# A change to a kernel

A Trainium2 kernel in raw Bass. Each change is traced through the code before it is run; then its result is given, and at the end why.

## The inputs

From the reference program:

~~~python
kernel_name = 'mk_xattn_ffn_d4_seqx_r8_530e8c'
~~~

The reference program's inputs, by name, type and shape:

~~~text
x: float32 [4, 256, 256]
itok_BxS_13_99985: int32 [4, 256]
ctx_2048: float32 [4, 256, 256]
L0_ffn_w1: float32 [682, 256]
L0_ffn_w3: float32 [682, 256]
L0_ffn_w2: float32 [256, 682]
L1_xattn_w: float32 [256]
L1_xattn_u: float32 [256]
L1_ffn_gate_weight: float32 [64, 256]
L1_ffn_inv_mapping: int32 [8, 8]
L1_ffn_mask_up_W: float32 [8, 256, 8]
L1_ffn_gate_W: float32 [8, 176, 256]
L1_ffn_gate_qa: float32 [8, 8, 8, 256]
L1_ffn_gate_qb: float32 [8, 8, 176, 8]
L1_ffn_gate_scale: float32 [8, 176]
L1_ffn_up_W: float32 [8, 176, 256]
L1_ffn_up_qa: float32 [8, 8, 8, 256]
L1_ffn_up_qb: float32 [8, 8, 176, 8]
L1_ffn_up_scale: float32 [8, 176]
L1_ffn_down_W: float32 [8, 256, 176]
L1_ffn_down_qa: float32 [8, 8, 8, 176]
L1_ffn_down_qb: float32 [8, 8, 256, 8]
L1_ffn_down_scale: float32 [8, 256]
L1_ffn_sh_gate_W: float32 [352, 256]
L1_ffn_sh_up_W: float32 [352, 256]
L1_ffn_sh_down_W: float32 [256, 352]
L2_xattn_Wq: float32 [256, 256]
L2_xattn_bq: float32 [256]
L2_xattn_Wkv: float32 [256, 512]
L2_xattn_bkv: float32 [512]
L2_xattn_Wp: float32 [256, 256]
L2_xattn_bp: float32 [256]
L2_ffn_w1: float32 [704, 256]
L2_ffn_w2: float32 [704, 256]
L2_ffn_w3: float32 [256, 704]
L3_xattn_Wq: float32 [256, 256]
L3_xattn_Wg: float32 [256, 256]
L3_xattn_bg: float32 [256]
L3_xattn_Wkv: float32 [512, 256]
L3_xattn_Wo: float32 [256, 256]
L3_ffn_gate_w: float32 [1024, 256]
L3_ffn_up_w: float32 [1024, 256]
L3_ffn_down_w: float32 [256, 1024]
~~~

## The kernel

This version passes the check below. Parts that the changes do not touch are left out, as marked.

~~~python
from contextlib import ExitStack
import math
import concourse.bass as bass
from concourse import mybir
ALU = mybir.AluOpType
ACT = mybir.ActivationFunctionType
AX = mybir.AxisListType
F32 = mybir.dt.float32
BF16 = mybir.dt.bfloat16
I32 = mybir.dt.int32
I16 = mybir.dt.int16
F32R = mybir.dt.float32r
P = 128
D = 256
KC = D // P
BATCH = 4
SEQ = 256
TOK = BATCH * SEQ
TT = TOK // P
HALF = 512
# ... lines 21 to 32 left out
HEADS = 16
HD = D // HEADS
# ... lines 35 to 43 left out
def build(nc, a, out, stop=None):
# ... lines 45 to 48 left out
    with ExitStack() as ctx:
        def sb(name, shape, dt=F32):
            return ctx.enter_context(nc.sbuf_tensor(name, shape, dt))
        def sem(name):
            return ctx.enter_context(nc.semaphore(name))
        ps = ctx.enter_context(nc.psum_tensor("ps", [P, 8, 512], F32))
# ... lines 55 to 57 left out
        sq = sb("sq", [P, KC, HALF])
# ... lines 59 to 65 left out
        ident_b = sb("ident_b", [P, P], BF16)
# ... lines 67 to 168 left out
        rt = dict(mx=c([TT]), sum=c([TT]), e=c([TT, NE]), sc=c([TT, NE + 2]), top=c([TT, 8]),
                  mr=c([TT, NE + 2]), wd=c([TT, NE]), wdT=c([TOK]), fl=c([TT, NE]), fm=c([TT, NE]),
                  gmx=c([TT * NF]), gt=c([TT, GATES]))
        moe = dict(xe=xc[:, 0], s=xc[:, 1], h=sq[:, 0, :], pack=sq[:, 1, :], wr=act_buf[:, :, :], sr=hid_buf[:, :, :],
# ... lines 173 to 176 left out
        q3 = c([TT, HEADS, 3, HD], BF16)
        k3 = c([TT, HEADS, 3, HD], BF16)
        k_end = c.at / 256
        q_s = c([HEADS, TOK], BF16)
        k_s = c([HEADS, TOK], BF16)
        v_tok = c([TT, D], BF16)
        q_tok = c([TT, D])
        k_tok = c([TT, D])
# ... lines 185 to 191 stand in the diff
        wq2 = c2([KC, D])
        bq_row = c2([D], parts=1)
        bk_row = c2([D], parts=1)
        wp2 = hid_buf[:, 1, :].rearrange("p (k n) -> p k n", k=KC)
        assert c.at / 256 <= late_at
# ... lines 197 to 202 stand in the diff
        wt_l2 = [c([KC, H2], F32R), c([KC, H2], F32R), c([6, D], F32R)]
        lx_nat = [c([KC, D]), c([KC, D]), c([KC, D]), c([4, D])]
        lx_t = [c([KC, D]), c([KC, D]), c([KC, D]), c([KC, 2 * D])]
        c3 = Cut(c.at / 256)
        xn_parts["l2"] = [c3([KC, TOK], F32R) for _ in range(2)]
        hid_parts["l2"] = c3([3, 2, HALF], F32R)
        assert c3.at / 256 <= late_at
        kf = c([TT, D])
# ... lines 211 to 233 left out
        dve_step, act_step, pool_step = sem("dve_step"), sem("act_step"), sem("pool_step")
        const_ready = sem("const_ready")
        load = {n: sem("load_" + n) for n in ("ctx", "x", "tid", "l0", "l1", "mu", "wku", "inv", "moe0", "moe1",
                                               "l2w", "l2x", "l2", "l3x", "bg", "l3")}
        turned, evac_act, evac_dve = sem("turned"), sem("evac_act"), sem("evac_dve")
        weights_fixed = sem("weights_fixed")
        x_ready = sem("x_ready")
        ln_mean, ln_xc, ln_sq, ln_var, ln_sd, ln_diag, ln_rows, xn_ready = (sem(n) for n in (
            "ln_mean", "ln_xc", "ln_sq", "ln_var", "ln_sd", "ln_diag", "ln_rows", "xn_ready"))
        hid_ready, act_ready, gated, hid_used, y_ready = (sem(n) for n in (
            "hid_ready", "act_ready", "gated", "hid_used", "y_ready"))
        xn_high, xn_low, hid_high, hid_low = (sem(n) for n in ("xn_high", "xn_low", "hid_high", "hid_low"))
        tern_part, tern_sum = sem("tern_part"), sem("tern_sum")
        mx_step = sem("mx_step")
        exp_in, exp_out = sem("exp_in"), sem("exp_out")
        wk_o, wk_e2, wk_p, wk_num = (sem(n) for n in ("wk_o", "wk_e2", "wk_p", "wk_num"))
        rt_logits, rt_wd, rt_wdt, rt_wdt_sb, rt_flat, rt_gt, rt_gatest, rt_gates_sb = (sem(n) for n in (
            "rt_logits", "rt_wd", "rt_wdt", "rt_wdt_sb", "rt_flat", "rt_gt", "rt_gatest", "rt_gates_sb"))
        moe_masked, moe_fixed, moe_turn_a, moe_turn_d, moe_ev_act, moe_ev_dve, slots_clear = (sem(n) for n in (
            "moe_masked", "moe_fixed", "moe_turn_a", "moe_turn_d", "moe_ev_act", "moe_ev_dve", "slots_clear"))
        moe_xh, moe_xl, moe_high = sem("moe_xh"), sem("moe_xl"), sem("moe_high")
        (moe_mu, moe_wrm, moe_srm, moe_xe, moe_wr, moe_sr, moe_a, moe_aw, moe_h, moe_s, moe_sm, moe_hg, moe_ad,
         moe_awd, moe_y, moe_x) = (sem(n) for n in (
             "moe_mu", "moe_wrm", "moe_srm", "moe_xe", "moe_wr", "moe_sr", "moe_a", "moe_aw", "moe_h", "moe_s",
             "moe_sm", "moe_hg", "moe_ad", "moe_awd", "moe_y", "moe_x"))
# ... lines 259 to 267 stand in the diff
            "lx_kv", "lx_min_r", "lx_exp_r", "lx_kf", "lx_v", "lx_sum", "lx_bd"))
        lx_qg, lx_qmin_r, lx_act, lx_qf, lx_att, lx_or, lx_x = (sem(n) for n in (
            "lx_qg", "lx_qmin_r", "lx_act", "lx_qf", "lx_att", "lx_or", "lx_x"))
        xt_turned, xt_copied, xq_ready, xq_turned, xq_copied = (sem(n) for n in (
            "xt_turned", "xt_copied", "xq_ready", "xq_turned", "xq_copied"))
        res_copied = sem("res_copied")
        m_gu, m_act, m_mul, m_h, m_ht, m_htc, m_o, m_res = (sem(n) for n in (
            "m_gu", "m_act", "m_mul", "m_h", "m_ht", "m_htc", "m_o", "m_res"))
        stored = [sem("stored_even"), sem("stored_odd")]
        groups = []
        def turn_in(rows, nat, dst, wait, fixed):
# ... lines 279 to 285 left out
            for r0, ws in todo:
                turns = [(P, w, k * 256 + j * P, nat[0:w, r0 // P + j, k * P:(k + 1) * P])
                         for k in range(KC) for j, w in enumerate(ws)]
                n = sum(ws)
# ... lines 290 to 335 left out
        def copied(g):
            n = sum(d == by_dve[g] for d in by_dve[0:g + 1])
# ... lines 338 to 359 left out
        def copy_out(eng, name, dve, part=None):
            for g in part_of(name, part):
# ... lines 362 to 364 left out
                for dst, m, col, step, n in groups[g][1]:
# ... lines 366 to 369 left out
                    else:
                        last = eng.activation(dst, src, ACT.Copy)
# ... lines 372 to 396 left out
        def ln_steps(n):
            if n < 6:
                return dict(mean=0, xc=0, sq=1, var=1, sd=2, diag=2, rows=2, xn=2, parts=2)
            if n == 6:
                return dict(mean=1, xc=1, sq=2, var=2, sd=3, diag=3, rows=4, xn=5, parts=5)
            return dict(mean=1, xc=1, sq=2, var=3, sd=4, diag=4, rows=5, xn=6, parts=7)
        def head_by_dve(n):
# ... lines 404 to 416 stand in the diff
            sp.dma_start(x_nat, a["x"].rearrange("b (c p) d -> p (b c) d", p=P)).then_inc(load["x"], 16)
            sp.dma_start(ctx_nat, a["ctx_2048"].rearrange("b (c p) d -> p (b c) d", p=P)).then_inc(load["ctx"], 16)
            sp.dma_start(tid, a["itok_BxS_13_99985"].rearrange("b s -> (b s)").partition_broadcast(P)
                         ).then_inc(load["tid"], 16)
            def rows_in(dst, src, s):
                full = src.shape[0] // P
                sp.dma_start(dst[:, 0:full, :], src[0:full * P, :].rearrange("(c p) d -> p c d", p=P)).then_inc(s, 16)
                if src.shape[0] % P:
                    sp.dma_start(dst[0:src.shape[0] % P, full, :], src[full * P:, :]).then_inc(s, 16)
# ... lines 426 to 429 left out
            sp.dma_start(gw_nat[0:NE, :], a["L1_ffn_gate_weight"]).then_inc(load["mu"], 16)
            for k in range(KC):
                sp.dma_start(mu_nat[:, k], a["L1_ffn_mask_up_W"][:, k * P:(k + 1) * P, :].rearrange("f p k -> p f k")
                             ).then_inc(load["mu"], 16)
            sp.dma_start(inv_row[0:NE], a["L1_ffn_inv_mapping"].rearrange("f k -> (f k)").partition_broadcast(NE)
# ... lines 435 to 439 left out
            def load_slot(f, s):
                b = slots[s]
                done = load[f"moe{s}"]
                f1 = bass.ds(f, 1)
                def go(dst, src, columns=False):
                    sp.dma_start(dst, src, allow_slow_non_contiguous=columns).then_inc(done, 16)
# ... lines 446 to 468 left out
            sp.wait_ge(x_ready, 2 * LN["wkv"] + 2)
            for n, d in (("L1_xattn_w", wk["w"]), ("L1_xattn_u", wk["u"])):
                sp.dma_start(d, a[n].rearrange("(k p) -> p k", p=P),
                             allow_slow_non_contiguous=True).then_inc(load["wku"], 16)
            sp.wait_ge(slots_clear, 1)
            load_slot(0, 0)
            load_slot(1, 1)
            with sp.Fori(1, NF // 2) as pair:
                for s in range(2):
                    sp.wait_ge(moe_turn_a, pair * 4 + (2 * s - 2))
                    sp.wait_ge(moe_turn_d, pair * 4 + (2 * s - 2))
                    load_slot(pair * 2 + s, s)
            sp.wait_ge(moe_x, 2 * NF + 1)
            bkv = a["L2_xattn_bkv"]
            for d, w in ((wkv2, a["L2_xattn_Wkv"]), (wq2, a["L2_xattn_Wq"])):
                sp.dma_start(d, w.rearrange("(k p) n -> p k n", p=P)).then_inc(load["l2w"], 16)
            sp.dma_start(bq_row, a["L2_xattn_bq"].unsqueeze(0)).then_inc(load["l2w"], 16)
            sp.dma_start(bk_row, bkv[0:D].unsqueeze(0)).then_inc(load["l2w"], 16)
            sp.wait_ge(x_ready, 2 * LN["l2x"] + 2)
            sp.dma_start(wp2, a["L2_xattn_Wp"].rearrange("(k p) n -> p k n", p=P)).then_inc(load["l2x"], 16)
            sp.dma_start(att_small["bvp"], bkv[D:2 * D].rearrange("(k p) -> p k", p=P),
# ... lines 490 to 495 stand in the diff
            sp.dma_start(bg, a["L3_xattn_bg"].rearrange("(k p) -> p k", p=P),
                             allow_slow_non_contiguous=True).then_inc(load["bg"], 16)
            rows = out.rearrange("b (c p) d -> (b c) p d", p=P)
            for t in range(TT):
                sp.wait_ge(m_res, t + 1)
                sp.dma_start(rows[t], res[:, t % 2, :]).then_inc(stored[t % 2], 16)
            for s in stored:
                sp.wait_ge(s, 16 * TT // 2)
        @block.gpsimd
        def _(pool):
# ... lines 506 to 516 left out
            step(pool.tensor_copy(ident_b[:, :], ident[:, :]))
            pool.sem_inc(const_ready, 1)
            hm = head_mask[:, :].rearrange("p (a b) -> p a b", a=P // HD)
            on = ones[:, :].rearrange("p (a b) -> p a b", a=P // HD)
            step(pool.affine_select(out=hm, in_=on, compare_op=ALU.is_ge, fill=0.0, base=0,
                                    pattern=[[-HD, P // HD], [0, HD]], channel_multiplier=1))
            step(pool.affine_select(out=hm, in_=hm, compare_op=ALU.is_ge, fill=0.0, base=HD - 1,
                                    pattern=[[HD, P // HD], [0, HD]], channel_multiplier=-1))
# ... lines 525 to 544 left out
            pool.sem_inc(const_ready, 1)
# ... lines 546 to 551 left out
            pool.sem_inc(slots_clear, 1)
# ... lines 553 to 564 left out
        def _(pe):
            def mm(o, l, r, start, stop):
                return pe.matmul(o, l, r, start=start, stop=stop)
            def ln_mean_of(name, h):
# ... lines 569 to 573 left out
                for k in range(KC):
                    last = mm(ps[:, ln_bank(name, h), :], mean_w[:, :], x_t[:, k, tok(h)], k == 0, k == KC - 1)
                last.then_inc(ln_mean, 1)
            def ln_var_of(name, h):
# ... lines 578 to 581 left out
                for j in range(4):
                    for k in range(KC):
                        last = mm(ps[:, ln_bank(name, h) + 1, j:j + 1], sq[:, k, j * P:(j + 1) * P], mean_w[:, 0:1],
                                  k == 0, k == KC - 1)
                last.then_inc(ln_var, 1)
            def ln_rows_of(name, h):
                pe.wait_ge(ln_diag, 2 * LN[name] + h + 1)
                mm(ps[:, ln_bank(name, h) + 1, :], ones[:, :], rsd_diag[:, :, :].rearrange("p a b -> p (a b)"), True,
# ... lines 590 to 644 left out
            def ternary(n):
# ... lines 646 to 648 left out
                mm(ps[:, 7, 0:6], ones[:, :], tern_s[n - 1][:, 0:6], True, True).then_inc(tern_sum, 1)
# ... lines 650 to 727 left out
            def correction(f, s, h):
# ... lines 729 to 736 left out
                mm(ps[:, 7, :], rep_r[0:GATES, :], g[1], False, True).then_inc(moe_wrm, 1)
# ... lines 738 to 745 left out
                mm(ps[:, 7, :], sc_rep_r[0:GATES, :], g[1], False, True).then_inc(moe_srm, 1)
            def in_parts(o, w, h, start, stop):
                m = w.shape[2] // KC
                for k in range(KC):
                    for i, j in ((0, 0), (0, 1), (1, 0)):
                        last = mm(o, w[:, i, k * m:(k + 1) * m], moe["xe_parts"][:, h, j, k, :],
# ... lines 752 to 760 left out
            def inner(f, s, h, last_expert):
# ... lines 762 to 773 left out
                mm(ps[:, 2, :], b["qbT"][0:64, :], aw[0:64, :], False, True).then_inc(moe_h, 1)
                mm(ps[:, 3, :], b["qbT"][64:128, :], aw[64:128, :], False, True).then_inc(moe_h, 1)
                mm(ps[0:PACK, 4, :], b["qb_restT"], aw, False, True).then_inc(moe_h, 1)
            def down_codes(f, s, h):
                n = f * 2 + h
                pe.wait_ge(moe_hg, n * 2 + 2)
                mm(ps[0:64, 2, :], slots[s]["dqaT"], moe["h"], True, False)
                mm(ps[0:64, 2, :], slots[s]["dqa_restT"][64:PACK, :], moe["pack"][64:PACK, :], False, True
                   ).then_inc(moe_ad, 1)
            def result_first(f, s, h):
                n = f * 2 + h
                pe.wait_ge(moe_x, n + 1)
                for o in range(KC):
                    mm(ps[:, 5 + o, :], slots[s]["dT"][:, o * P:(o + 1) * P], moe["h"], True, False)
            def result_second(f, s, h):
                n = f * 2 + h
                pe.wait_ge(moe_awd, n + 1)
                for o in range(KC):
                    last = mm(ps[:, 5 + o, :], slots[s]["packT"][0:PACK, o * P:(o + 1) * P], moe["pack"][0:PACK, :],
                              False, True)
                last.then_inc(moe_y, 1)
            def unit(f, s, h, final):
                ahead = (f, s, 1) if h == 0 else (f + 1, 1 - s, 0)
                inner(f, s, h, final)
                if not final or h == 0:
                    correction(*ahead)
                down_codes(f, s, h)
                if not final:
# ... lines 802 to 804 left out
                if not final or h == 0:
# ... lines 806 to 809 left out
            with pe.Fori(0, NF // 2 - 1) as pair:
# ... lines 811 to 820 left out
            for n in range(2 * TT):
# ... lines 822 to 832 left out
                for k in range(KC):
                    mm(o, src[:, k, t * P:(t + 1) * P], w[:, k, 0:D], k == 0, False)
                mm(o, ones[0:1, :], row, False, True).then_inc(pj_ready, 1)
            for h in range(TH):
                for o in range(KC):
                    n = 2 * h + o
                    bnk = (4, 5, 6, 7)[n]
                    for k in range(KC):
                        last = mm(ps[:, bnk, :], wkv2[:, k, D + o * P:D + (o + 1) * P], ctx_t[:, k, tok(h)],
                                  k == 0, k == KC - 1)
                    last.then_inc(v_ready, 1)
            for n in range(2 * HEADS):
# ... lines 845 to 852 left out
                for t in range(TT):
                    last = pe.transpose(o[0:3 * HD, t * P:(t + 1) * P],
                                        src[:, t, n % HEADS].rearrange("p a b -> p (a b)"), ident_b[:, :])
                last.then_inc(head_turned, 1)
            pe.wait_ge(vn_ready, 1)
            for k in range(KC):
                o = ps[:, 2 + k, :].bitcast(BF16)
                for t in range(TT):
                    last = pe.transpose(o[:, t * P:(t + 1) * P], vn_t[:, k, t * P:(t + 1) * P], ident_b[:, :])
# ... lines 862 to 911 stand in the diff
                    for j in range(4):
                        last = pe.transpose(ps[:, 2 * h + k, j * P:(j + 1) * P],
                                            o_tok[:, 4 * h + j, k * P:(k + 1) * P], ident[:, :])
                    last.then_inc(ot_turned, 1)
            for h in range(TH):
                pe.wait_ge(ot_copied, 2 * h + 2)
                for o in range(KC):
                    for k in range(KC):
                        last = mm(ps[:, 4 + 2 * h + o, :], wp2[:, k, o * P:(o + 1) * P], o_t[:, k, tok(h)],
# ... lines 921 to 933 left out
            for t in range(TT):
# ... lines 935 to 940 left out
                for j in range(2):
                    for k in range(KC):
                        last = mm(ps[:, 2 * j + t % 2, 0:D], ctx_t[:, k, t * P:(t + 1) * P],
# ... lines 944 to 947 left out
            for b in range(BATCH):
                for m in range(KC):
                    for j in range(2):
                        t = 2 * b + j
                        last = mm(ps[:, b, m * (P + 1):(m + 1) * (P + 1)], kf[:, t, m * P:(m + 1) * P], v1[:, t, m, :],
# ... lines 953 to 956 left out
            def batch(b):
                return slice(b * SEQ, (b + 1) * SEQ)
            def query_and_gate(b):
# ... lines 960 to 962 left out
                for j in range(2):
                    for o in range(KC):
                        for k in range(KC):
                            last = mm(ps[:, j, o * SEQ:(o + 1) * SEQ], lx_t[j][:, k, o * P:(o + 1) * P],
# ... lines 967 to 969 left out
            for b in range(BATCH):
                pe.wait_ge(lx_qf, b + 1)
                for j, w in enumerate((bd, dd)):
                    for m in range(KC):
                        last = mm(ps[:, 2 + j, m * SEQ:(m + 1) * SEQ], w[:, b, m, :], lx_q[:, b % 2, m, :], True, True)
# ... lines 975 to 981 left out
                for o in range(KC):
                    for k in range(KC):
                        last = mm(ps[:, 4, o * SEQ:(o + 1) * SEQ], lx_t[2][:, k, o * P:(o + 1) * P],
# ... lines 985 to 1014 left out
            def gate_up(t):
# ... lines 1016 to 1018 left out
                for i in range(4):
                    j, c2_ = divmod(i, 2)
# ... lines 1021 to 1054 left out
        def _(act):
            def ln_sq_of(name, h):
# ... lines 1057 to 1060 left out
                act.activation(sq[:, :, :], xc[:, h], ACT.Square).then_inc(ln_sq, 1)
# ... lines 1062 to 1066 left out
            def ln_high(name, h):
                if name in SPLIT:
                    act.wait_ge(xn_ready, 2 * LN[name] + h + 1)
                    act.activation(xn_parts[name][0][:, :, tok(h)], xn_t[:, :, tok(h)], ACT.Copy).then_inc(xn_high, 1)
# ... lines 1071 to 1077 left out
            def ffn(s, func, scale=None):
                at = ln_steps(s["n"])
                for h in range(TH):
                    norm = INSIDE[s["name"]][h]
                    for i in range(s["n"]):
# ... lines 1083 to 1087 left out
                        act.activation(act_buf[0:r, u % 2, :], ps[0:r, 2 * (u % 2), :], func,
                                       scale=1.0 if scale is None else scale[0:r, :]).then_inc(act_ready, 1)
                        if s["split"] and i:
                            hidden_high(s, h, i - 1)
                        if norm and i == at["sq"]:
# ... lines 1093 to 1111 left out
            for k in range(KC):
                for j, names in enumerate((("e1", "e2"), ("e3", "e4"))):
                    for i, nm in enumerate(names):
                        if nm == "e2":
                            act.wait_ge(wk_e2, k + 1)
                        else:
                            act.wait_ge(exp_in, 3 * k + (1 if nm == "e1" else 3))
                        act.activation(wk[nm], wk[nm], ACT.Exp).then_inc(exp_out, 1)
# ... lines 1120 to 1122 left out
            def copy_first(f, s):
                b = slots[s]
                act.wait_ge(moe_turn_a, f * 2 + 1)
                act.activation(b["qaT"][:, 0, :], ps[:, 1, 0:256], ACT.Copy)
                act.activation(b["dqa_restT"][0:PACK], ps[0:PACK, 1, 320:384], ACT.Copy)
                act.activation(b["dqaT"], ps[:, 1, 256:320], ACT.Copy).then_inc(moe_ev_act, 1)
            def copy_second(f, s):
                b = slots[s]
                act.wait_ge(moe_turn_a, f * 2 + 2)
                act.activation(b["restT"][:, 0, :], ps[:, 1, 0:KC * PACK], ACT.Copy)
                act.activation(b["qbT"], ps[:, 1, 256:384], ACT.Copy)
                act.activation(b["qb_restT"], ps[:, 1, 384:384 + PACK], ACT.Copy).then_inc(moe_ev_act, 1)
# ... lines 1135 to 1137 left out
            act.activation(rt["e"], rt["e"], ACT.Exp).then_inc(exp_out, 1)
            act.wait_ge(rt_wdt, 1)
            act.activation(rt["wdT"][0:NE, :].rearrange("p (a b) -> p a b", a=2), ps[0:NE, 1:3, :], ACT.Copy
                           ).then_inc(rt_wdt_sb, 1)
            act.wait_ge(exp_in, 8)
            act.activation(rt["fm"], rt["fm"], ACT.Exp).then_inc(exp_out, 1)
            act.wait_ge(rt_gatest, 1)
            act.activation(gate_parts[0:GATES, 0, :].rearrange("p (a b) -> p a b", a=2), ps[0:GATES, 1:3, :],
                           ACT.Copy).then_inc(rt_gates_sb, 1)
            def spread(f, s, h):
                n = f * 2 + h
                act.wait_ge(moe_wrm, n + 1)
                act.activation(moe["wr"][:, h, :], ps[:, 7, :], ACT.Copy).then_inc(moe_wr, 1)
                act.wait_ge(moe_srm, n + 1)
                act.activation(moe["sr"][:, h, :], ps[:, 7, :], ACT.Copy).then_inc(moe_sr, 1)
            def x_high(f, s, h):
                act.wait_ge(moe_xe, f * 2 + (h + 1))
                act.activation(moe["xe_parts"][:, h, 0], moe["xe"], ACT.Copy).then_inc(moe_xh, 1)
            def unit(f, s, h, final):
# ... lines 1157 to 1161 left out
                if not final or h == 0:
# ... lines 1163 to 1165 left out
                if not final:
# ... lines 1167 to 1169 left out
            with act.Fori(0, NF // 2 - 1) as pair:
# ... lines 1171 to 1178 left out
            for n in range(2 * TT):
# ... lines 1180 to 1183 left out
                if n < TT:
                    act.activation(k_tok[:, t, :], ps[:, n % 4, 0:D], ACT.Copy).then_inc(pj_used, 1)
                else:
                    act.activation(q_tok[:, t, :], ps[:, n % 4, 0:D], ACT.Copy, scale=1.0 / math.sqrt(HD)
                                   ).then_inc(pj_used, 1)
            for n in range(2 * HEADS):
                if not head_by_dve(n):
                    act.wait_ge(head_turned, n + 1)
                    if n and head_by_dve(n - 1):
                        act.wait_ge(head_copied, n)
# ... lines 1194 to 1225 stand in the diff
            ln_high("l2", 0)
            copy_out(act, "l2", False, (1, 2))
            ffn(l2, ACT.Sigmoid)
            copy_out(act, "lx", False)
            ln_sq_of("l3x", 1)
            for t in range(TT):
                if t == TT // 2:
                    ln_sd_of("l3x", 1)
                act.wait_ge(lx_kv, 2 * t + 2)
                act.activation(v1[:, t, :, 0:P], ps[:, 2 + t % 2, 0:D].rearrange("p (m n) -> p m n", m=KC), ACT.Copy
# ... lines 1236 to 1239 left out
                act.activation(lx_exp[:, t % 2, :], lx_min[:, t % 2, :], ACT.Exp).then_inc(lx_exp_r, 1)
            act.wait_ge(load["bg"], 16)
            for b in range(BATCH):
                act.wait_ge(lx_qmin_r, b + 1)
                act.activation(lx_qmin[:, b % 2], lx_qmin[:, b % 2], ACT.Exp).then_inc(lx_act, 1)
# ... lines 1245 to 1247 left out
                for o in range(KC):
                    last = act.activation(lx_gate[:, b % 2, o, :], ps[:, 1, o * SEQ:(o + 1) * SEQ], ACT.Sigmoid,
                                          bias=bg[:, o:o + 1])
# ... lines 1251 to 1255 left out
            for n in range(4, 8):
                h, k = divmod(n - 4, 2)
                act.wait_ge(xt_turned, n + 1)
                act.activation(x_tok[:, 4 * h:4 * h + 4, k * P:(k + 1) * P],
                               ps[:, n - 4, :].rearrange("p (t d) -> p t d", t=4), ACT.Copy).then_inc(res_copied, 1)
            for n in range(4):
                h, k = divmod(n, 2)
                act.wait_ge(xq_turned, n + 1)
                act.activation(xq_t[:, k, tok(h)], ps[:, 4 + k, :], ACT.Copy).then_inc(xq_copied, 1)
# ... lines 1265 to 1269 left out
            def hidden_copied(t):
# ... lines 1271 to 1273 left out
                act.activation(hq_t[:, t % 2].rearrange("p a b -> p (a b)").rearrange("p (a b) -> p a b", a=2), ps[:, 4:6, :],
                               ACT.Copy).then_inc(m_htc, 1)
# ... lines 1276 to 1281 left out
        def _(dve):
# ... lines 1283 to 1288 left out
            TS, TTN, STT = dve.tensor_scalar, dve.tensor_tensor, dve.scalar_tensor_tensor
            def b3(v, n):
                return v.unsqueeze(2).to_broadcast([P, v.shape[1], n])
# ... lines 1292 to 1296 left out
            def ln_diag_of(name, h):
                n = 2 * LN[name] + h
                dve.wait_ge(ln_sd, n + 1)
                step(dve.reciprocal(rsd[:, h, :], sd[:, h, :]))
# ... lines 1301 to 1361 left out
            def ternary(ws, h, st, tmp, wait, n):
# ... lines 1363 to 1366 left out
                def piece(i):
# ... lines 1368 to 1397 left out
                    if i == TERN_SUM + 4:
                        dve.sem_inc(weights_fixed, 1)
# ... lines 1400 to 1415 left out
            dve.sem_inc(x_ready, 2)
# ... lines 1417 to 1440 left out
            for k in range(KC):
# ... lines 1442 to 1454 left out
                dve.sem_inc(wk_o, 1)
                step(STT(W["e1"], o0, w, o1, ALU.add, ALU.subtract))
                dve.sem_inc(exp_in, 1)
# ... lines 1458 to 1460 left out
                dve.sem_inc(exp_in, 2)
# ... lines 1462 to 1468 left out
                dve.sem_inc(wk_p, 1)
# ... lines 1470 to 1525 left out
            dve.sem_inc(exp_in, 1)
            copy_second(0, 0)
            dve.wait_ge(exp_out, 9)
            step(dve.tensor_reduce(R["sum"], R["e"], AX.X, ALU.add))
# ... lines 1530 to 1546 left out
            dve.sem_inc(exp_in, 1)
# ... lines 1548 to 1584 left out
            def unit(f, s, h, final, round_):
# ... lines 1586 to 1600 left out
                if not final or h == 0:
# ... lines 1602 to 1604 left out
                if not final or h == 0:
                    x_low(*ahead)
                if not final:
                    (copy_first, copy_second)[h](f + 1, 1 - s)
                if not final or h == 0:
                    weighted_codes(*ahead)
                if not final and h == 0:
# ... lines 1612 to 1618 left out
            dve.sem_inc(moe_x, 1)
# ... lines 1620 to 1625 left out
            with dve.Fori(0, NF // 2 - 1) as pair:
# ... lines 1627 to 1635 left out
            dve.sem_inc(weights_fixed, 1)
# ... lines 1637 to 1641 left out
            A = att_small
            ln_diag_of("l2x", 1)
            ln_xn_of("l2x", 1)
            def split_heads(is_q, h):
                dve.wait_ge(pj_used, is_q * TT + 4 * h + 4)
                half = slice(4 * HEADS * h, 4 * HEADS * (h + 1))
                s_ = (A["sq"].rearrange("p t h -> p (t h)") if is_q else A["sk"])[:, half]
                amax, inv = A["amax"][:, half], A["inv"][:, half]
                v = (q_tok if is_q else k_tok)[:, 4 * h:4 * h + 4, :].rearrange("p t (h d) -> p (t h) d", d=HD)
                o = (q3 if is_q else k3)[:, 4 * h:4 * h + 4].rearrange("p t h c d -> p (t h) c d")
                step(dve.tensor_reduce(amax, v, AX.X, ALU.max, apply_absolute_value=True))
                step(TS(s_, amax, 1.0 / 127.0, 1e-8, ALU.mult, ALU.max))
                step(dve.reciprocal(inv, s_))
                step(TTN(v, v, b3(inv, HD), ALU.mult))
                if is_q:
                    step(TS(v, v, ROUND, None, ALU.add))
                    for c_ in range(3):
                        last = TS(o[:, :, c_, :], v, ROUND, None, ALU.subtract)
                else:
                    step(TS(v, v, ROUND, ROUND, ALU.add, ALU.subtract))
                    step(TTN(v, v, b3(s_, HD), ALU.mult))
# ... lines 1663 to 1674 left out
            for h in range(TH):
                for o in range(KC):
                    dve.wait_ge(v_ready, 2 * h + o + 1)
                    step(TS(v_t[:, o, tok(h)], ps[:, 4 + 2 * h + o, :], A["bvp"][:, o:o + 1], None, ALU.add))
            step(dve.tensor_reduce(A["vmax"], v_t, AX.X, ALU.max, apply_absolute_value=True))
            step(TS(A["sv"], A["vmax"], 1.0 / 127.0, 1e-8, ALU.mult, ALU.max))
            step(dve.reciprocal(A["vinv"], A["sv"]))
            for o in range(KC):
                step(TS(v_t[:, o, :], v_t[:, o, :], A["vinv"][:, o:o + 1], ROUND, ALU.mult, ALU.add))
            TS(vn_t, v_t, ROUND, None, ALU.subtract).then_inc(vn_ready, 1)
            for n in range(2 * HEADS):
                if head_by_dve(n):
                    dve.wait_ge(head_turned, n + 1)
                    dve.wait_ge(head_copied, n)
                    dst = (k_s, q_s)[n // HEADS]
                    dve.tensor_copy(dst[0:3 * HD, n % HEADS, :], ps[0:3 * HD, n % 2, :].bitcast(BF16)
                                    ).then_inc(head_copied, 1)
            for k in range(KC):
# ... lines 1693 to 1729 stand in the diff
                TS(o_t[:, k, tok(h)], ps[:, n, :], A["sv"][:, k:k + 1], None, ALU.mult).then_inc(ot_copied, 1)
            for h in range(TH):
                dve.wait_ge(att_done, h + 1)
                for o in range(KC):
                    last = STT(x_t[:, o, tok(h)], ps[:, 4 + 2 * h + o, :], A["bpp"][:, o:o + 1], x_t[:, o, tok(h)],
                               ALU.add, ALU.add)
                    if o == 0:
# ... lines 1737 to 1748 left out
            for t in range(TT):
# ... lines 1750 to 1755 left out
                TS(lx_min[:, t % 2, :], ps[:, t % 2, 0:D], 0.0, None, ALU.min).then_inc(lx_min_r, 1)
                dve.wait_ge(lx_exp_r, t + 1)
                STT(kf[:, t, :], ps[:, t % 2, 0:D], 0.0, lx_exp[:, t % 2, :], ALU.max, ALU.add).then_inc(lx_kf, 1)
            for b in range(BATCH):
                dve.wait_ge(lx_sum, b + 1)
                for m in range(KC):
                    c0 = m * (P + 1)
                    step(TTN(bd[:, b, m, :], ps[:, b, c0:c0 + P], head_mask[:, :], ALU.mult))
                    step(TS(dd[:, b, m, :], head_mask[:, :], ps[:, b, c0 + P:c0 + P + 1], None, ALU.mult))
            dve.sem_inc(lx_bd, 1)
            def query_negative(b):
# ... lines 1767 to 1769 left out
                TS(lx_qmin[:, b % 2], ps[:, 0, :].rearrange("p (k t) -> p k t", k=KC), 0.0, None, ALU.min
# ... lines 1771 to 1779 left out
            for b in range(BATCH):
                dve.wait_ge(lx_att, b + 1)
                step(TS(lx_den, ps[:, 3, :].rearrange("p (k t) -> p k t", k=KC), 1e-6, None, ALU.add))
                step(dve.reciprocal(lx_den, lx_den))
# ... lines 1784 to 1795 left out
                if b % 2:
                    dve.wait_ge(lx_x, b + 1)
                    dve.sem_inc(x_ready, 1)
# ... lines 1799 to 1857 left out
~~~

## The check

Each version is built for the chip and then run in the instruction-level simulator with its race detector on. The run must end, and the outputs must be finite and agree with the reference within bounds. A version can fail by a data race, a semaphore race, a deadlock, NaN or inf, wrong values, a read of memory that it has not written, or a refusal by the build. The simulator fills memory that was never written with NaN and refuses most reads of bytes that still belong to an earlier tile.

## Change 1, to the kernel above

~~~diff
--- before.py
+++ after.py
@@ -185,7 +185,7 @@
         v_t = xc[:, :, :, :].rearrange("p h k t -> p (h k t)").rearrange("p (k t) -> p k t", k=KC)
         vn_t = sq[:, :, :].rearrange("p k t -> p (k t)").bitcast(BF16).rearrange("p (k t) -> p k t", k=KC)
         att_small = dict(amax=c([TT * HEADS]), inv=c([TT * HEADS]), sq=c([TT, HEADS]), sk=c([TT * HEADS]),
-                         z=c([TT, HEADS]), rz=c([HEADS]), nm=c([2]), bias=c([2]), sv=c([KC]), vinv=c([KC]),
+                         z=c([TT, HEADS]), rz=c([HEADS]), nm=c([3]), bias=c([3]), sv=c([KC]), vinv=c([KC]),
                          vmax=c([KC]), bvp=c([KC]), bpp=c([KC]), vout=c([KC]))
         c2 = Cut(0)
         wkv2 = c2([KC, 2 * D])
@@ -197,6 +197,7 @@
         c2 = Cut(0)
         att_y = xc[:, :, :, :].rearrange("p h k t -> p (h k t)").bitcast(I16).rearrange("p (s t) -> p s t", t=TOK)
         att_pt = c2([4, TT, P], BF16)
+        att_yt = c2([4, TT, P], I16)
         assert c2.at / 256 <= k_end
         o_tok, o_t = q_tok, k_tok.rearrange("p a b -> p (a b)").rearrange("p (k t) -> p k t", k=KC)
         c = Cut(0)
@@ -259,9 +260,10 @@
         pj_ready, pj_used, v_ready, qk_split, head_turned, head_copied = (sem(n) for n in (
             "pj_ready", "pj_used", "v_ready", "qk_split", "head_turned", "head_copied"))
         vn_ready, vn_turned, v_copied = sem("vn_ready"), sem("vn_turned"), sem("v_copied")
-        att_s, att_max, att_bias, att_exp, att_t, att_copied_act, att_copied_dve, att_o, att_o_used = (
-            sem(n) for n in ("att_s", "att_max", "att_bias", "att_exp", "att_t", "att_copied_act",
+        att_s, att_max, att_bias, att_exp, att_copied_act, att_copied_dve, att_o, att_o_used = (
+            sem(n) for n in ("att_s", "att_max", "att_bias", "att_exp", "att_copied_act",
                              "att_copied_dve", "att_o", "att_o_used"))
+        att_t = [sem(f"att_t{i}") for i in range(4)]
         att_rz = sem("att_rz")
         ot_turned, ot_copied, att_done = sem("ot_turned"), sem("ot_copied"), sem("att_done")
         lx_kv, lx_min_r, lx_exp_r, lx_kf, lx_v, lx_sum, lx_bd = (sem(n) for n in (
@@ -404,13 +406,17 @@
             return n >= 2 * HEADS - 14 and n % 2 == 1
         def tok(h):
             return slice(h * HALF, (h + 1) * HALF)
-        def probs_by_dve(j):
-            return j % 8 in (0, 1, 3, 4, 6)
-        def probs_copied(t, u):
-            mine = probs_by_dve(u % HEADS)
-            a_tile = sum(probs_by_dve(j) == mine for j in range(HEADS))
-            here = sum(probs_by_dve(j) == mine for j in range(u % HEADS + 1))
-            return (att_copied_dve if mine else att_copied_act), (t + u // HEADS) * a_tile + here
+        UNITS = TT * HEADS
+        PROBS_LAG, VALUES_LAG = 3, 5
+        def score_banks(u):
+            return slice(2 * (u % 3), 2 * (u % 3) + 2)
+        def probs_by_dve(u):
+            return u % 3 != 2
+        def probs_copied(u):
+            mine = probs_by_dve(u)
+            return (att_copied_dve if mine else att_copied_act), sum(probs_by_dve(j) == mine for j in range(u + 1))
+        def turned_back(u):
+            return att_t[u % 4], 16 * (u // 4 + 1)
         block = ctx.enter_context(nc.Block())
         @block.sync
         def _(sp):
@@ -490,6 +496,12 @@
                              allow_slow_non_contiguous=True).then_inc(load["l2x"], 16)
             sp.dma_start(att_small["bpp"], a["L2_xattn_bp"].rearrange("(k p) -> p k", p=P),
                              allow_slow_non_contiguous=True).then_inc(load["l2x"], 16)
+            for u in range(UNITS):
+                sp.wait_ge(att_exp, u + 1)
+                if u >= 4:
+                    sp.wait_ge(*probs_copied(u - 4))
+                sp.dma_start_transpose(att_yt[:, u % 4].bitcast(BF16), att_y[:, u % 4, :].bitcast(BF16)
+                                       ).then_inc(att_t[u % 4], 16)
             sp.wait_ge(x_ready, 2 * LN["l2"] + 2)
             for w, n in zip(lx_nat, ("L3_xattn_Wq", "L3_xattn_Wg", "L3_xattn_Wo", "L3_xattn_Wkv")):
                 rows_in(w, a[n], load["l3x"])
@@ -862,50 +874,30 @@
                 last.then_inc(vn_turned, 1)
             pe.wait_ge(head_copied, 2 * HEADS)
             pe.wait_ge(v_copied, KC)
-            def scores(t, i):
-                t, i = t + i // HEADS, i % HEADS
+            def scores(u):
+                t, i = divmod(u, HEADS)
+                if u >= 3:
+                    pe.wait_ge(att_exp, u - 2)
                 for kh in range(2):
-                    last = mm(ps[:, 2 * (i % 2) + kh, :], q_s[0:3 * HD, i, bass.ds(t * P, P)],
+                    last = mm(ps[:, 2 * (u % 3) + kh, :], q_s[0:3 * HD, i, t * P:(t + 1) * P],
                               k_s[0:3 * HD, i, kh * 512:(kh + 1) * 512], True, True)
                 last.then_inc(att_s, 1)
-            def turn_probs(t, j):
-                pe.wait_ge(att_exp, t * HEADS + (j + 1))
-                if not (isinstance(t, int) and t * HEADS + j < 2):
-                    pe.wait_ge(*probs_copied(t, j - 2))
-                o = ps[:, 4 + j % 2, :].bitcast(BF16)
-                y = att_y[:, j % 4, :].bitcast(BF16)
+            def values(u):
+                t, j = divmod(u, HEADS)
+                pe.wait_ge(*probs_copied(u))
+                if j == 0 and t >= 2:
+                    pe.wait_ge(att_o_used, t - 1)
                 for k in range(TT):
-                    last = pe.transpose(o[:, k * P:(k + 1) * P], y[:, k * P:(k + 1) * P], ident_b[:, :])
-                last.then_inc(att_t, 1)
-            def values(t, j):
-                pe.wait_ge(*probs_copied(t, j))
-                if j == 0:
-                    pe.wait_ge(att_o_used, t + 1)
-                for k in range(TT):
-                    last = mm(ps[:, 6, j * HD:(j + 1) * HD], att_pt[:, j % 4, k, :],
+                    last = mm(ps[:, 6 + t % 2, j * HD:(j + 1) * HD], att_pt[:, u % 4, k, :],
                               v_tok[:, k, j * HD:(j + 1) * HD], k == 0, k == TT - 1)
                 if j == HEADS - 1:
                     last.then_inc(att_o, 1)
-            def query_tile(t, final):
-                for i in range(4, HEADS + 4):
-                    if i < HEADS or not final:
-                        pe.wait_ge(att_exp, t * HEADS + (i - 1))
-                        scores(t, i)
-                    values(t, i - 4)
-                    if i - 2 < HEADS or not final:
-                        turn_probs(t, i - 2)
-            scores(0, 0)
-            scores(0, 1)
-            pe.wait_ge(att_exp, 1)
-            scores(0, 2)
-            turn_probs(0, 0)
-            pe.wait_ge(att_exp, 2)
-            scores(0, 3)
-            turn_probs(0, 1)
-            with pe.Fori(0, TT - 1) as t:
-                query_tile(t, False)
-            query_tile(TT - 1, True)
-            pe.wait_ge(att_o_used, TT + 1)
+            for u in range(UNITS + VALUES_LAG):
+                if u < UNITS:
+                    scores(u)
+                if u >= VALUES_LAG:
+                    values(u - VALUES_LAG)
+            pe.wait_ge(att_o_used, TT)
             pe.wait_ge(load["l2x"], 16 * 3)
             for h in range(TH):
                 for k in range(KC):
@@ -1194,32 +1186,26 @@
                     dst = (k_s, q_s)[n // HEADS]
                     act.activation(dst[0:3 * HD, n % HEADS, :], ps[0:3 * HD, n % 2, :].bitcast(BF16), ACT.Copy
                                    ).then_inc(head_copied, 1)
-            def exponentials(t, i):
-                act.wait_ge(att_bias, t * HEADS + (i + 1))
-                if not (isinstance(t, int) and t * HEADS + i < 4):
-                    act.wait_ge(att_t, t * HEADS + (i - 3))
-                t, i = t + i // HEADS, i % HEADS
-                act.activation(att_y[:, i % 4, :].rearrange("p (a b) -> p a b", a=2),
-                               ps[:, 2 * (i % 2):2 * (i % 2) + 2, :], ACT.Exp,
-                               bias=att_small["bias"][:, i % 2:i % 2 + 1],
-                               scale=att_small["sq"][:, bass.ds(t, 1), i],
-                               accum_out=att_small["z"][:, bass.ds(t, 1), i]).then_inc(att_exp, 1)
-            def probs_copy(t, j):
-                if not probs_by_dve(j % HEADS):
-                    act.wait_ge(att_t, t * HEADS + (j + 1))
-                    act.activation(att_pt[:, j % 4].rearrange("p a b -> p (a b)"),
-                                   ps[:, 4 + j % 2, :].bitcast(I16), ACT.Copy).then_inc(att_copied_act, 1)
-            def query_tile(t, final):
-                for i in range(4, HEADS + 3 if final else HEADS + 4):
-                    if i < HEADS or not final:
-                        exponentials(t, i)
-                    probs_copy(t, i - 3)
-            for i in range(4):
-                exponentials(0, i)
-            probs_copy(0, 0)
-            with act.Fori(0, TT - 1) as t:
-                query_tile(t, False)
-            query_tile(TT - 1, True)
+            def exponentials(u):
+                t, i = divmod(u, HEADS)
+                act.wait_ge(att_bias, u + 1)
+                if u >= 4:
+                    act.wait_ge(*turned_back(u - 4))
+                act.activation(att_y[:, u % 4, :].rearrange("p (a b) -> p a b", a=2), ps[:, score_banks(u), :], ACT.Exp,
+                               bias=att_small["bias"][:, u % 3:u % 3 + 1], scale=att_small["sq"][:, t, i:i + 1],
+                               accum_out=att_small["z"][:, t, i:i + 1]).then_inc(att_exp, 1)
+            def probs_copy(u):
+                if not probs_by_dve(u):
+                    act.wait_ge(*turned_back(u))
+                    if u >= 4:
+                        act.wait_ge(att_s, min(u - 4 + VALUES_LAG + 2, UNITS))
+                    act.activation(att_pt[:, u % 4].rearrange("p a b -> p (a b)"),
+                                   att_yt[:, u % 4].rearrange("p a b -> p (a b)"), ACT.Copy).then_inc(att_copied_act, 1)
+            for u in range(UNITS + PROBS_LAG):
+                if u < UNITS:
+                    exponentials(u)
+                if u >= PROBS_LAG:
+                    probs_copy(u - PROBS_LAG)
             ln_sq_of("l2", 0)
             copy_out(act, "l2", False, (0, 2))
             ln_sd_of("l2", 0)
@@ -1693,37 +1679,38 @@
                 dve.wait_ge(vn_turned, k + 1)
                 dve.tensor_copy(v_tok[:, :, k * P:(k + 1) * P],
                                 ps[:, 2 + k, :].bitcast(BF16).rearrange("p (t d) -> p t d", t=TT)).then_inc(v_copied, 1)
-            def row_bias(t, i):
-                n, b = t * HEADS + (i + 1), i % 2
-                dve.wait_ge(att_s, n)
-                dve.tensor_reduce(A["nm"][:, b:b + 1], ps[:, 2 * b:2 * b + 2, :], AX.XY, ALU.max, negate=True
+            def row_bias(u):
+                t, i = divmod(u, HEADS)
+                b = u % 3
+                dve.wait_ge(att_s, u + 1)
+                dve.tensor_reduce(A["nm"][:, b:b + 1], ps[:, score_banks(u), :], AX.XY, ALU.max, negate=True
                                   ).then_inc(att_max, 1)
-                dve.wait_ge(att_max, n)
-                TS(A["bias"][:, b:b + 1], A["nm"][:, b:b + 1], A["sq"][:, bass.ds(t + i // HEADS, 1), i % HEADS],
+                dve.wait_ge(att_max, u + 1)
+                TS(A["bias"][:, b:b + 1], A["nm"][:, b:b + 1], A["sq"][:, t, i:i + 1],
                    math.log(255.0), ALU.mult, ALU.add).then_inc(att_bias, 1)
-            def probs_copy(t, j):
-                if probs_by_dve(j % HEADS):
-                    dve.wait_ge(att_t, t * HEADS + (j + 1))
-                    dve.tensor_copy(att_pt[:, j % 4].rearrange("p a b -> p (a b)"),
-                                    ps[:, 4 + j % 2, :].bitcast(I16)).then_inc(att_copied_dve, 1)
-            def query_tile(t, final):
-                for i in range(4, HEADS + 3 if final else HEADS + 4):
-                    if i < HEADS or not final:
-                        row_bias(t, i)
-                    probs_copy(t, i - 3)
+            def probs_copy(u):
+                if probs_by_dve(u):
+                    dve.wait_ge(*turned_back(u))
+                    if u >= 4:
+                        dve.wait_ge(att_s, min(u - 4 + VALUES_LAG + 2, UNITS))
+                    dve.tensor_copy(att_pt[:, u % 4].rearrange("p a b -> p (a b)"),
+                                    att_yt[:, u % 4].rearrange("p a b -> p (a b)")).then_inc(att_copied_dve, 1)
+            def tile_out(t):
                 dve.wait_ge(att_o, t + 1)
-                dve.reciprocal(A["rz"], A["z"][:, bass.ds(t, 1), :].rearrange("p a h -> p (a h)")).then_inc(att_rz, 1)
+                dve.reciprocal(A["rz"], A["z"][:, t, :]).then_inc(att_rz, 1)
                 dve.wait_ge(att_rz, t + 1)
-                TTN(o_tok[:, bass.ds(t, 1), :].rearrange("p a (h d) -> p (a h) d", d=HD),
-                    ps[:, 6, 0:D].rearrange("p (h d) -> p h d", d=HD), b3(A["rz"], HD), ALU.mult
+                TTN(o_tok[:, t, :].rearrange("p (h d) -> p h d", d=HD),
+                    ps[:, 6 + t % 2, 0:D].rearrange("p (h d) -> p h d", d=HD), b3(A["rz"], HD), ALU.mult
                     ).then_inc(att_o_used, 1)
-            dve.sem_inc(att_o_used, 1)
-            for i in range(4):
-                row_bias(0, i)
-            probs_copy(0, 0)
-            with dve.Fori(0, TT - 1) as t:
-                query_tile(t, False)
-            query_tile(TT - 1, True)
+            for u in range(UNITS + PROBS_LAG):
+                if u < UNITS:
+                    row_bias(u)
+                if u >= PROBS_LAG:
+                    probs_copy(u - PROBS_LAG)
+                if u >= 2 * HEADS and u % HEADS == HEADS // 2:
+                    tile_out(u // HEADS - 2)
+            for t in range(TT - 2, TT):
+                tile_out(t)
             for n in range(4):
                 h, k = divmod(n, 2)
                 dve.wait_ge(ot_turned, n + 1)
~~~

### Trace

1. The diff in order.
 - `att_small`: `nm`, `bias` grow from 2 to 3 columns.
 - New `att_yt`, `[4, TT, P]` I16, behind `att_pt` in the `Cut(0)` region.
 - `att_t` becomes four semaphores.
 - Helpers: `UNITS` = 128, lags 3 and 5, `score_banks`, `probs_by_dve` on u % 3, `probs_copied(u)`, `turned_back(u)`.
 - SP: 128 `dma_start_transpose` from `att_y` slot u % 4 to `att_yt` slot u % 4.
 - PE: flat unit loop; scores in banks 0 to 5, values in banks 6 and 7; probability transposes removed; the last `att_o_used` wait falls from TT + 1 to TT.
 - ACT: flat loop, copies read `att_yt`.
 - DVE: flat loop, `tile_out(t)`, and `dve.sem_inc(att_o_used, 1)` removed.

2. Space. `att_pt` is 4·8·128·2 = 8192 bytes and `att_yt` the same, 16384 together. `k_end` lies behind `q3` and `k3`, 8·16·3·16·2 = 12288 bytes each, so at least 24576. The assert holds. The four extra bytes-wide columns in `att_small` are 8 bytes in all.

3. Who still uses those bytes? `att_yt` may lie over `q3` and `k3`. Their last readers are the head transposes. DMA 0 waits `att_exp` 1, which needs `att_s` 1, issued after `pe.wait_ge(head_copied, 2 * HEADS)`. The older readers are finished.

4. The transposing DMA. Its operand is 2 bytes wide, SBUF to SBUF, 128 partitions, issued from SP. The Trainium skill's DMA page requires HWDGE, an SBUF destination and a partition dim that is a multiple of 16; all hold. All 128 are on the one SP stream, so the warning about two transposing streams does not apply among them. How the builder maps a `[128, 1024]` source to a `[128, 8, 128]` destination is not printed.

5. Slots of `att_y`. Is unit 4 written while DMA 0 reads? `exponentials(4)` waits `turned_back(0)` = `att_t[0]` ≥ 16, the full count. `exponentials(127)` waits `turned_back(123)` = (`att_t[3]`, 16·31 = 496); 31 DMAs on that semaphore (3, 7, ..., 123) give 496. Can increments of DMA 4 fill the count for DMA 0? DMA 4 waits `probs_copied(0)`, whose copy itself waited for `att_t[0]` ≥ 16. It cannot.

6. Slots of `att_yt` and `att_pt`. DMA u waits for copy u - 4. DVE has units with u % 3 in {0, 1}; `probs_copied(4)` is DVE count 4 (0, 1, 3, 4). Copy u into `att_pt` waits `att_s` ≥ u + 3. On PE, `values(u - 4)` is issued in trip u + 1, and `scores(u + 2)` in trip u + 2 brings `att_s` to u + 3. The TensorE page says matmuls complete in program order, so the values are finished. At the end, u = 127: min(130, 128) = 128, `scores(127)`. But `values(123)` is issued in trip 128, after `scores(127)` in trip 127. Is copy 127 into `att_pt` slot 3 then ordered behind `values(123)`? `att_s` = 128 says nothing of it. Unit 127 has 127 % 3 = 1, so DVE does it. In DVE's loop it falls in trip 130, after `tile_out(5)` at u = 120. That does not cover `values(123)`. So a possible race exists there: `values(123)` reads slot 3 and the DVE copy writes it. Unit 126 (u % 3 = 0, DVE) waits min(129, 128) = 128 and has the same gap for `values(122)`, issued in trip 127 after `scores(127)`. This is open, late in the run.

7. Score banks and bias. `scores(3)` reuses banks 0 and 1 after `att_exp` ≥ 1, so `exponentials(0)` has read them, and it followed `row_bias(0)`. `bias` column u % 3 is rewritten only after `att_s` ≥ u + 1, behind `att_exp` ≥ u - 2. Before unit 0, banks 4 to 7 were read for `v_t` before `vn_ready`, for which PE waits. Closed.

8. Value banks and `att_o_used`. PE has `if j == 0 and t >= 2: pe.wait_ge(att_o_used, t - 1)`. Tile 0 uses bank 6, tile 1 bank 7, tile 2 bank 6 again after one `tile_out`. The count matches the removed seed increment: `tile_out(0)` gives 1, and the final wait of 8 matches eight tiles. Is `tile_out(0)` reached in time?

9. PE side by hand. Trip 20 issues `scores(20)`, then `values(15)`, which increments `att_o` to 1. Trip 37 issues `scores(37)`, so `att_s` reaches 38, then `values(32)`: divmod(32, 16) = (2, 0), so it waits `att_o_used` ≥ 1. `scores(38)` is in trip 38, behind this wait.

10. DVE side by hand. `if u >= 2 * HEADS and u % HEADS == HEADS // 2: tile_out(u // HEADS - 2)` is first true at u = 40, giving `tile_out(0)`. Before it stand `row_bias(38)`, `row_bias(39)` and `row_bias(40)`. `row_bias(38)` begins with `dve.wait_ge(att_s, 39)`. Only `scores(38)` raises `att_s` to 39.

11. Closing the ring. PE stands in `values(32)` for `att_o_used` ≥ 1. DVE stands in `row_bias(38)` for `att_s` ≥ 39. The only printed increment of `att_o_used` is in `tile_out`; the seed `dve.sem_inc(att_o_used, 1)` is deleted. Can another engine help? ACT and SP do not touch either semaphore. Copies through DVE trip 37 cover unit 34, so the copy of unit 32 is done and PE's other wait passes; the ring is exactly these two. It does not depend on timing.

12. Weighing. The ring of step 11 forms on every schedule, at unit 38 of 128. The possible race of step 6 concerns units 122 to 127, which are never reached. A refusal of the three-dimensional transpose destination is the remaining doubt, without printed support. The forecast is that PE and DVE wait on each other for ever.

Verdict before the run: it deadlocks (chance of passing: 3 in 100).

### Result

The version deadlocked.

~~~text
DeadlockException: Deadlock detected!
simulate(): machine quiescent with 44 timeline(s) still parked — deadlock:
  core 0 I-2811: parked on SemWait { wait: SyncWait { sync_type: semaphore, id: 201, ant_name: Some("att_o_used"), wait_mode: sem_ge_imm, wait_value: Some(1), wait_reg: None }, receive_overhead_ns: 29 }
  core 0 I-2830: parked on Devic
~~~

## Trying a fix

Steps 9 to 11 found this fault. The printed wait, `att_o_used` for 1, is PE's in `values(32)`; the other 43 timelines are cut. `tile_out(0)` must precede `row_bias(38)`: trip 24 serves. Step 6's gap at units 126 and 127 is mended too.

~~~diff
--- before.py
+++ after.py
@@ -893,4 +893,6 @@
                 if j == HEADS - 1:
                     last.then_inc(att_o, 1)
+                elif UNITS - VALUES_LAG - 1 <= u < UNITS - 4:
+                    last.then_inc(att_s, 1)
             for u in range(UNITS + VALUES_LAG):
                 if u < UNITS:
@@ -1199,5 +1201,5 @@
                     act.wait_ge(*turned_back(u))
                     if u >= 4:
-                        act.wait_ge(att_s, min(u - 4 + VALUES_LAG + 2, UNITS))
+                        act.wait_ge(att_s, u - 4 + VALUES_LAG + 2)
                     act.activation(att_pt[:, u % 4].rearrange("p a b -> p (a b)"),
                                    att_yt[:, u % 4].rearrange("p a b -> p (a b)"), ACT.Copy).then_inc(att_copied_act, 1)
@@ -1693,5 +1695,5 @@
                     dve.wait_ge(*turned_back(u))
                     if u >= 4:
-                        dve.wait_ge(att_s, min(u - 4 + VALUES_LAG + 2, UNITS))
+                        dve.wait_ge(att_s, u - 4 + VALUES_LAG + 2)
                     dve.tensor_copy(att_pt[:, u % 4].rearrange("p a b -> p (a b)"),
                                     att_yt[:, u % 4].rearrange("p a b -> p (a b)")).then_inc(att_copied_dve, 1)
@@ -1708,8 +1710,7 @@
                 if u >= PROBS_LAG:
                     probs_copy(u - PROBS_LAG)
-                if u >= 2 * HEADS and u % HEADS == HEADS // 2:
-                    tile_out(u // HEADS - 2)
-            for t in range(TT - 2, TT):
-                tile_out(t)
+                if u >= HEADS and u % HEADS == HEADS // 2:
+                    tile_out(u // HEADS - 1)
+            tile_out(TT - 1)
             for n in range(4):
                 h, k = divmod(n, 2)
~~~

`tile_out(0)` in DVE trip 24 needs `values(15)`, PE trip 20, whose copies stand by trip 18, so no ring remains. Seven tiles go out in the loop and `tile_out(7)` after it. `values(122)` and `values(123)` raise `att_s` to 129 and 130, the counts that copies 126 and 127 await. The remaining risk is the block order that the transposing DMA writes, which no printed line settles, or a later clash hidden by the deadlock. Chance of passing: 81 in 100.

The patched version passed the check.

The run confirms that the ring is gone and that the block order of the transposing DMA agrees with the reference; the patched version was not run on a chip. The patch cures the fault and keeps the change whole. In trip 24 DVE now waits for `values(15)`. No run tested the `att_s` hunks alone, so the race that they mend is shown by the code and not by a run.

## Why change 1 failed

A drain whose count the producer awaits must stand in its engine's order before any wait that only the producer's later work can satisfy. This comes from issue order and counts in the code.

The earlier code used one bank and a seeded count. There DVE ran each tile's output at the end of `query_tile`, before it needed scores that PE issued behind the next wait.

The second fault has its own rule: a count stands for the reads of a slot only if its last counted increment comes after them. A cap at `UNITS` breaks that for the last two copies. Before the change PE issued `values(t, i - 4)` ahead of `turn_probs(t, i - 2)`, so a copy's wait on `att_t` also covered the earlier values of its slot.

A chip would hang as well: the Trainium skill's page "Debugging Trainium Hangs" names unsatisfiable semaphore waits as a cause.

The trace in hindsight. Steps 9 to 11 decided it, and the ring is right. Step 11 has false words. "Copies through DVE trip 37 cover unit 34, so the copy of unit 32 is done": 32 % 3 = 2, so ACT copies unit 32, in its trip 35. "ACT and SP do not touch either semaphore": ACT waits on `att_s` in `probs_copy`, though it never increments it. Step 2's "four extra bytes-wide columns" are two columns.

Step 6's second fault stands on the printed lines: the wait capped at 128 leaves copies 126 and 127 unordered with `values(122)` and `values(123)`. The patched version lacks it, since `att_s` reaches 129 and 130 only with those two. Reaching the deadlock already settled step 12's doubt about the build: the transpose operands were accepted.

To carry over. When a drain is moved to a chosen trip of a software-pipelined loop, compare the trip in which the producer first waits for it (37) with the last producer trip that the draining engine needs before it gets there (40).
